# A change to a kernel

A Trainium2 kernel in Tile for eight cores. Each change is traced through the code before it is run; then its result is given, and at the end why.

## The kernel

This version passes the check below.

~~~python
import numpy as np
import ml_dtypes
import concourse.tile as tile
from concourse import bass, mybir
from concourse.libnrt import PhysicalAddress, get_dma_mask_from_physical, logical_to_physical_core_id
from concourse.replica_groups import get_cc_xor_peer_info
AF = mybir.ActivationFunctionType
OP = mybir.AluOpType
BF = mybir.dt.bfloat16
F32 = mybir.dt.float32
U32 = mybir.dt.uint32
POOL = mybir.EngineType.Pool
KW = 1024
VW = 32 * 17
MN, MD, KVW = KW + VW, KW + VW + 512, KW + VW + 1024
ALL = [list(range(8))]
def input_shard_spec():
    return {"L0_attn_hidden_states": (("core_a", "core_b"), None, None)}
def _tables():
    bf = ml_dtypes.bfloat16
    p = np.arange(128)
    tok = 8 * (p % 16) + p // 16
    slope = (1.0 / np.power(2.0, np.arange(1, 33, dtype=np.float32) * (8.0 / 32))).astype(np.float32)
    ex = np.zeros((2, 128, 2, 2, 32, 5), np.float32)
    for h in range(2):
        for t, blk in enumerate((h, 3 - h)):
            pos = (blk * 128 + tok).astype(np.float32)
            ks = pos[:, None] * slope[None, :]
            hi = ks.astype(bf).astype(np.float32)
            mid = (ks - hi).astype(bf).astype(np.float32)
            lo = (ks - hi - mid).astype(bf).astype(np.float32)
            ex[h, :, t, 0, :, 0:3] = 1.0
            ex[h, :, t, 0, :, 3] = -hi
            ex[h, :, t, 1, :, 0] = hi
            ex[h, :, t, 1, :, 1] = mid
            ex[h, :, t, 1, :, 2] = lo
            ex[h, :, t, 1, :, 3:5] = 1.0
    fl = np.zeros((2, 128, 4), np.float32)
    fl[0, :, 1] = 1.0
    fl[1, :, 0] = 1.0
    fl[:, :, 2:4] = np.where(fl[:, :, 0:2] > 0, 0.0, -1e30)
    eye = np.eye(128)
    mkq = np.where(tok[None, :] < tok[:, None], -1e30, 0.0)
    mqg = np.where(8 * np.arange(16)[None, :] > tok[:, None], -1e30, 0.0)
    return ex.reshape(256, 640).astype(bf), fl.reshape(256, 4), np.concatenate([eye, mkq, mqg], 1).astype(bf)
def kernel(tc, ins, outs):
    nc = tc.nc
    x = ins["L0_attn_hidden_states"]
    Wqkv, Wout = ins["L0_attn_Wqkv"], ins["L0_attn_Wout"]
    We, be = ins["L0_ffn_W_e"], ins["L0_ffn_b_e"]
    Wg, bg = ins["L0_ffn_W_gate"], ins["L0_ffn_b_gate"]
    out = outs[0]
    exn, fln, cst = _tables()
    ex_d = nc.inline_tensor(exn, name="alibi_ex")
    fl_d = nc.inline_tensor(fln, name="var_flags")
    cst_d = nc.inline_tensor(cst, name="const_tab")
    nc.scalar.preload_act_table_set("natural_log_exp_and_others")
    pid = nc.partition_id()
    h = pid % 2
    with tc.sbuf_pool(name="const", bufs=1) as cp, tc.sbuf_pool(name="work", bufs=2) as wp, \
            tc.sbuf_pool(name="small", bufs=2) as sp, tc.psum_pool(name="psum", bufs=5) as pp, \
            tc.psum_pool(name="accp", bufs=1) as ap_:
        def T(name, shape, dt=BF, tag=None):
            return cp.tile(shape, dt, name=name, tag=tag or name)
        def ps(shape, dt=F32):
            return pp.tile(shape, dt, name="ps", tag="ps")
        xall = T("xall", [128, 4, 512])
        for k in range(4):
            nc.sync.dma_start(out=xall[:, k, :], in_=x[0, 128 * k:128 * k + 128, :].rearrange("(a b) d -> b a d", b=8))
        cstt = T("cst", [128, 272])
        nc.scalar.dma_start(out=cstt[:], in_=cst_d[:, :])
        ident = cstt[:, 0:128]
        mkq = cstt[:, 128:256]
        mqg = cstt[:, 256:272]
        wg = T("wg", [128, 4, 8])
        nc.scalar.dma_start(out=wg[:], in_=Wg[:, :].rearrange("(c p) e -> p c e", p=128))
        bgt = T("bgt", [128, 8])
        nc.scalar.dma_start(out=bgt[:], in_=bg[:].partition_broadcast(128))
        wn = T("wn", [128, 12, 512])
        we = [T(f"we{e}", [128, 4, 512]) for e in range(8)]
        beb = T("beb", [128, 8, 512])
        won = T("won", [128, 4, 512], tag="xall")
        def load_wn(i):
            nc.sync.dma_start(out=wn[:, 4 * i:4 * i + 4, :],
                              in_=Wqkv[512 * i:512 * i + 512, :].rearrange("(a p) d -> p a d", p=128))
        def load_be(a, b):
            nc.gpsimd.dma_start(out=beb[:, a:b, :].rearrange("p e h -> p (e h)"),
                                in_=be[a:b, :].rearrange("e h -> (e h)").partition_broadcast(128))
        load_wn(1)
        load_be(0, 2)
        for e in range(8):
            nc.sync.dma_start(out=we[e][:], in_=We[e].rearrange("(c p) h -> p c h", p=128))
            if e == 1:
                load_be(2, 8)
            if e in (1, 3):
                load_wn(2 if e == 1 else 0)
        nc.sync.dma_start(out=won[:], in_=Wout[:, :].rearrange("(a p) d -> p a d", p=128))
        fl = T("fl", [128, 4], F32)
        nc.sync.dma_start(out=fl[:], in_=fl_d[bass.ds(h * 128, 128), :])
        ex = T("ex", [128, 4, 32, 5])
        nc.sync.dma_start(out=ex[:].rearrange("p a b c -> p (a b c)"), in_=ex_d[bass.ds(h * 128, 128), :])
        wqb, bqb, wkb = (T(n, [128, 512]) for n in ("wqb", "bqb", "wkb"))
        for d_, n in ((wqb, "L0_attn_q_ln_w"), (bqb, "L0_attn_q_ln_b"), (wkb, "L0_attn_k_ln_w")):
            nc.sync.dma_start(out=d_[:], in_=ins[n][:].partition_broadcast(128))
        ones = T("ones", [128, 128])
        nc.gpsimd.memset(ones[:], 1.0)
        epst = T("eps", [128, 1], F32)
        nc.gpsimd.memset(epst[:], 1e-5)
        zero = T("zero", [128, 512])
        nc.gpsimd.memset(zero[:], 0.0)
        iota_i = T("iota_i", [128, 8], mybir.dt.int32)
        nc.gpsimd.iota(iota_i[:], [[1, 8]], base=0, channel_multiplier=0)
        iota8 = T("iota8", [128, 8], F32)
        nc.gpsimd.tensor_copy(iota8[:], iota_i[:])
        xt = [T(f"x{t}", [128, 512]) for t in range(2)]
        nc.vector.tensor_copy(xt[0][:].unsqueeze(1), xall[:, bass.ds(h, 1), :])
        nc.vector.tensor_copy(xt[1][:].unsqueeze(1), xall[:, bass.ds(3 - h, 1), :])
        strips = {}
        for t in range(2):
            for s in range(2):
                st = T(f"strip{t}{s}", [128, 32, 32])
                nc.gpsimd.memset(st[:].rearrange("p a b -> p (a b)").bitcast(F32), 0.0)
                strips[t, s] = st
        kv = [T(f"kv{t}", [128, KVW]) for t in range(2)]
        for t in range(2):
            nc.gpsimd.memset(kv[t][:, MN:KVW].bitcast(F32), 0.0)
            nc.gpsimd.memset(kv[t][:, KW:KW + VW].rearrange("p (h c) -> p h c", c=17)[:, :, 16:17], 1.0)
        rkv = [T(f"rkv{i}", [128, KVW]) for i in range(2)]
        qT = T("qT", [128, 2, KW])
        def rstd_of(mv, name):
            r = sp.tile([128, 1], F32, name=f"r_{name}")
            nc.scalar.activation(r[:], mv[:, 1:2], AF.Ln, bias=epst[:], scale=1.0)
            nc.scalar.activation(r[:], r[:], AF.Exp, scale=-0.5)
            return r
        def stats(src, name):
            st = sp.tile([128, 6], F32, name=f"st_{name}")
            nc.vector.bn_stats(st[:], src)
            mv = sp.tile([128, 2], F32, name=f"mv_{name}")
            nc.vector.bn_aggr(mv[:], st[:])
            return mv, rstd_of(mv, name)
        def transposed(src, name, ev):
            p = ps([128, 4, 128], BF)
            for c in range(4):
                nc.tensor.transpose(p[:, c, :], src[:, 128 * c:128 * c + 128], ident)
            d = wp.tile([128, 4, 128], BF, name=name)
            ev(d[:], p[:])
            return d
        acopy = lambda o, i: nc.scalar.copy(o, i)
        vcopy = lambda o, i: nc.vector.tensor_copy(o, i)
        def norm(src, mv, r, name):
            xn = wp.tile([128, 512], BF, name=name)
            nc.vector.tensor_scalar(xn[:], src, mv[:, 0:1], r[:], OP.subtract, OP.mult)
            return xn
        def masks(lp, name):
            m8 = sp.tile([128, 8], F32, name=f"m8{name}")
            nc.vector.max(m8[:], lp)
            ix = sp.tile([128, 8], U32, name=f"ix{name}")
            nc.vector.max_index(ix[:], m8[:], lp)
            ixf = sp.tile([128, 2], F32, name=f"ixf{name}")
            nc.vector.tensor_copy(ixf[:], ix[:, 0:2])
            a = sp.tile([128, 8], F32, name=f"ma{name}")
            nc.vector.tensor_scalar(a[:], iota8[:], ixf[:, 0:1], 0.25, OP.is_equal, OP.mult)
            b = sp.tile([128, 8], F32, name=f"mb{name}")
            nc.vector.tensor_scalar(b[:], iota8[:], ixf[:, 1:2], 0.25, OP.is_equal, OP.mult)
            m = sp.tile([128, 8], F32, name=f"mm{name}")
            nc.vector.tensor_tensor(m[:], a[:], b[:], OP.add)
            return m
        def ffn_e(e, t, xnT, m, acc, add):
            p = ps([128, 512])
            for c in range(4):
                nc.tensor.matmul(p[:], xnT[t][:, c, :], we[e][:, c, :], start=c == 0, stop=c == 3)
            z = wp.tile([128, 512], BF, name="ffz", bufs=3)
            nc.vector.tensor_tensor(z[:], p[:], beb[:, e, :], OP.add)
            if e == 0:
                nc.scalar.activation(acc[t][:], z[:], AF.Relu, scale=m[t][:, e:e + 1])
                return None
            r = wp.tile([128, 512], BF, name="ffr", bufs=4)
            nc.scalar.activation(r[:], z[:], AF.Relu, scale=m[t][:, e:e + 1])
            if e < 7:
                add(acc[t][:], acc[t][:], r[:], OP.add)
            return r
        mvs, rs, xnT, msk, acc = [], [], [], [], []
        csp = ps([128, 8])
        for c in range(4):
            nc.tensor.matmul(csp[:], ones[:], wg[:, c, :], start=c == 0, stop=c == 3)
        cs = T("cs", [128, 8], F32)
        nc.vector.tensor_copy(cs[:], csp[:])
        def gate(lps, mv, r, name):
            a = sp.tile([128, 8], F32, name=f"ga{name}")
            nc.vector.tensor_scalar(a[:], cs[:], mv[:, 0:1], None, OP.mult)
            b = sp.tile([128, 8], F32, name=f"gb{name}")
            nc.vector.tensor_tensor(b[:], lps, a[:], OP.subtract)
            l = sp.tile([128, 8], F32, name=f"gl{name}")
            nc.vector.scalar_tensor_tensor(l[:], b[:], r[:], bgt[:], OP.mult, OP.add)
            return masks(l[:], name)
        for t in range(2):
            mv, r = stats(xt[t][:], f"a{t}")
            xT = transposed(xt[t], "xT", acopy)
            lp = ps([128, 8])
            for c in range(4):
                nc.tensor.matmul(lp[:], xT[:, c, :], wg[:, c, :], start=c == 0, stop=c == 3)
            xn = norm(xt[t][:], mv, r, "xn")
            xnT.append(transposed(xn, "xnT", vcopy))
            msk.append(gate(lp[:], mv, r, f"a{t}"))
            acc.append(wp.tile([128, 512], BF, name=f"acc{t}"))
        wqT = T("wqT", [128, 4, 1536])
        woT = T("woT", [128, 4, 512])
        def wtrans(i, ev):
            p = ps([128, 4, 128], BF)
            src = wn[:, i, :] if i < 12 else won[:, i - 12, :]
            for c in range(4):
                nc.tensor.transpose(p[:, c, :], src[:, 128 * c:128 * c + 128], ident)
            ev(wqT[:, :, 128 * i:128 * i + 128] if i < 12 else woT[:, :, 128 * (i - 12):128 * (i - 12) + 128], p[:])
        for i in range(4, 8):
            wtrans(i, acopy if i % 2 else vcopy)
        x1 = [T(f"x1_{t}", [128, 512], F32) for t in range(2)]
        base = [T(f"base{t}", [128, 512], F32, tag=f"qp{t}") for t in range(2)]
        last = [None, None]
        def f1(e, t):
            last[t] = ffn_e(e, t, xnT, msk, acc, nc.gpsimd.tensor_tensor)
            if e == 6:
                nc.gpsimd.tensor_tensor(base[t][:], acc[t][:], xt[t][:], OP.add)
        xT2 = [None, None]
        def ln2(t):
            nc.vector.tensor_tensor(x1[t][:], last[t][:], base[t][:], OP.add)
            st = stats(x1[t][:], f"b{t}")
            return norm(x1[t][:], *st, "xn")
        LEAD = 3
        extra = {3: [8, 9], 4: [10, 11], 5: [0, 1], 6: [2, 3]}
        for e in range(8):
            f1(e, 0)
            if e >= LEAD:
                f1(e - LEAD, 1)
            for i in extra.get(e, []):
                wtrans(i, acopy)
        n0 = ln2(0)
        for e in range(8 - LEAD, 8):
            f1(e, 1)
            if e == 8 - LEAD:
                wtrans(12, acopy)
            if e == 9 - LEAD:
                wtrans(13, acopy)
        xT2[0] = transposed(n0, "xnT", acopy)
        n1 = ln2(1)
        for t in range(2):
            for s in range(2):
                nc.gpsimd.tensor_copy(strips[t, s][:, :, 16:21], ex[:, 2 * t + s, :, :])
        qA = T("qA", [128, 512])
        nc.gpsimd.tensor_tensor(qA[:], wqb[:], wkb[:], OP.mult)
        nc.gpsimd.tensor_scalar(qA[:], qA[:], 0.25, None, OP.mult)
        qB = T("qB", [128, 512])
        nc.gpsimd.tensor_tensor(qB[:], bqb[:], wkb[:], OP.mult)
        nc.gpsimd.tensor_scalar(qB[:], qB[:], 0.25, None, OP.mult)
        us = {}
        def proj(t, s):
            p = ps([128, 512])
            for c in range(4):
                nc.tensor.matmul(p[:], xT2[t][:, c, :], wqT[:, c, 512 * s:512 * s + 512], start=c == 0, stop=c == 3)
            u = wp.tile([128, 512], BF, name="u", bufs=6)
            nc.scalar.copy(u[:], p[:])
            us[t, s] = u
        def kchain(t):
            u = us[t, 1]
            nc.vector.tensor_scalar(u[:], u[:], 8.0, -8.0, OP.min, OP.max)
            mv, r = stats(u[:], f"k{t}")
            st = strips[t, 1]
            nc.vector.tensor_scalar(st[:, :, 0:16], u[:].rearrange("p (h c) -> p h c", c=16), mv[:, 0:1], r[:],
                                    OP.subtract, OP.mult)
        def vchain(t):
            vv = kv[t][:, KW:KW + VW].rearrange("p (h c) -> p h c", c=17)[:, :, 0:16]
            nc.gpsimd.tensor_scalar(vv, us[t, 2][:].rearrange("p (h c) -> p h c", c=16), 8.0, -8.0, OP.min, OP.max)
        def qchain(t):
            u = us[t, 0]
            nc.vector.tensor_scalar(u[:], u[:], 8.0, -8.0, OP.min, OP.max)
            mv, r = stats(u[:], f"q{t}")
            w = wp.tile([128, 512], BF, name="w")
            nc.vector.tensor_scalar(w[:], u[:], mv[:, 0:1], r[:], OP.subtract, OP.mult)
            nc.vector.tensor_tensor(w[:], w[:], qA[:], OP.mult)
            nc.vector.tensor_tensor(strips[t, 0][:, :, 0:16], w[:].rearrange("p (h c) -> p h c", c=16),
                                    qB[:].rearrange("p (h c) -> p h c", c=16), OP.add)
        def strans(t, s, dst, ev):
            p = ps([128, 8, 128], BF)
            sf = strips[t, s][:].rearrange("p a b -> p (a b)")
            for g in range(8):
                nc.tensor.transpose(p[:, g, :], sf[:, 128 * g:128 * g + 128], ident)
            ev(dst, p[:].rearrange("p a b -> p (a b)"))
        def kstats(t):
            k3 = kv[t][:, 0:KW].rearrange("p (g k) -> p g k", g=8)
            st = []
            for n, op in (("x", OP.max), ("n", OP.min)):
                a = wp.tile([128, 8, 64], BF, name="ka")
                nc.vector.tensor_tensor(a[:], k3[:, :, 0:64], k3[:, :, 64:128], op)
                b = wp.tile([128, 8, 32], BF, name="kb")
                nc.vector.tensor_tensor(b[:], a[:, :, 0:32], a[:, :, 32:64], op)
                c_ = sp.tile([128, 8, 16], BF, name=f"kc{n}")
                nc.vector.tensor_tensor(c_[:], b[:, :, 0:16], b[:, :, 16:32], op)
                st.append(c_)
            dn = kv[t][:, MN:MN + 512].rearrange("p (g j k) -> p g j k", g=8, j=4)
            dd = kv[t][:, MD:MD + 512].rearrange("p (g j k) -> p g j k", g=8, j=4)
            for j in range(4):
                r_ = slice(32 * j, 32 * j + 32)
                nc.vector.tensor_tensor(dd[r_, :, j, :], st[0][r_, :, :], st[1][r_, :, :], OP.subtract)
                nc.scalar.copy(dn[r_, :, j, :], st[1][r_, :, :])
        proj(0, 1)
        proj(0, 2)
        kchain(0)
        vchain(0)
        xT2[1] = transposed(n1, "xnT", acopy)
        proj(0, 0)
        strans(0, 1, kv[0][:, 0:KW], acopy)
        proj(1, 1)
        qchain(0)
        proj(1, 2)
        kchain(1)
        vchain(1)
        kstats(0)
        proj(1, 0)
        strans(1, 1, kv[1][:, 0:KW], acopy)
        kstats(1)
        strans(0, 0, qT[:, 0, :], acopy)
        for i in (14, 15):
            wtrans(i, acopy)
        recv = [T(f"recv{t}", [128, 8, 512]) for t in range(2)]
        coll = tc.collective(replica_groups=ALL, shared_outs=[a[:] for a in (*rkv, *recv)], sems=4)
        cc = coll.__enter__()
        if True:
            for arm in tc.SwitchCoreId([POOL], n=128):
                peer = get_cc_xor_peer_info(arm.logical, 1, node_id_4=0)
                par = arm.logical % 2
                for i in range(2):
                    src = kv[0] if i == 0 else kv[1 if par == 1 else 0]
                    cc.remote_dma(rkv[i][:], src[:], remote_sem=cc.sems[i], pid=peer.peer_pid, routing_id=peer.peer_routing_id,
                                  dma_engine_mask=peer.peer_dma_mask)
                n = bin(peer.peer_dma_mask).count("1")
                for i in range(2):
                    cc.wait_inc(cc.sems[i], n, acquire=[rkv[i][:]])
        oacc = [ap_.tile([128, 512], F32, name=f"oacc{t}") for t in range(2)]
        oaccx = ap_.tile([128, 512], F32, name="oaccx")
        for o in (*oacc, oaccx):
            nc.tensor.matmul(o[:], zero[:, 0:128], zero[:], start=True, stop=False, skip_group_check=True)
        vv2 = [T(f"vv{t}", [128, VW]) for t in range(2)]
        for t in range(2):
            nc.vector.tensor_scalar(vv2[t][:], rkv[1][:, KW:KW + VW], fl[:, t:t + 1], None, OP.mult)
        def oslot(t, hh):
            return oacc[t][:, 17 * hh:17 * hh + 17] if hh < 30 else \
                oaccx[:, 17 * (2 * t + hh - 30):17 * (2 * t + hh - 30) + 17]
        K = [kv[0][:, 0:KW], kv[1][:, 0:KW], rkv[0][:, 0:KW], rkv[1][:, 0:KW]]
        V = [kv[0][:, KW:KW + VW], kv[1][:, KW:KW + VW], rkv[0][:, KW:KW + VW]]
        qchain(1)
        strans(1, 0, qT[:, 1, :], acopy)
        def bound(kvt, q_, qp, causal, name):
            p = ps([128, 512])
            if causal:
                nc.tensor.matmul(p[:].rearrange("p (a b) -> p a b", b=16), ident,
                                 mqg.unsqueeze(1).to_broadcast([128, 32, 16]), start=True, stop=False,
                                 skip_group_check=True)
            for a, o in ((q_, MN), (qp[:], MD)):
                for g in range(8):
                    nc.tensor.matmul(p[:, 64 * g:64 * g + 64], a[:, 128 * g:128 * g + 128],
                                     kvt[:, o + 64 * g:o + 64 * g + 64], start=not causal and o == MN and g == 0,
                                     stop=o == MD, skip_group_check=True)
            m = T(f"ub_{name}", [128, 32], F32)
            nc.vector.tensor_reduce(m[:], p[:].rearrange("p (a b) -> p a b", b=16), mybir.AxisListType.X, OP.max)
            return m[:]
        def pos(q_, name):
            qp = T(f"qp{name}", [128, KW])
            nc.vector.tensor_scalar(qp[:], q_, 0.0, None, OP.max)
            return qp
        def shift(t, ms):
            m = ms[0]
            for i, o in enumerate(ms[1:]):
                n = T(f"mc{t}_{i}", [128, 32], F32)
                nc.vector.tensor_tensor(n[:], m, o, OP.max)
                m = n[:]
            nc.vector.tensor_scalar(strips[t, 0][:, :, 20], m, -1.0, 78.0, OP.mult, OP.add)
            strans(t, 0, qM[:, t, :], vcopy)
        qM = T("qM", [128, 2, KW])
        qv0 = T("qv0", [128, KW])
        nc.vector.tensor_copy(qv0[:].unsqueeze(1), qT[:, bass.ds(1 - h, 1), :])
        p0, p1 = pos(qT[:, 0, :], "0"), pos(qT[:, 1, :], "1")
        pv = pos(qv0[:], "v")
        mL = bound(kv[0], qT[:, 0, :], p0, True, "L")
        mM = bound(kv[0], qT[:, 1, :], p1, False, "M")
        mD = bound(kv[1], qT[:, 1, :], p1, True, "D")
        mV = bound(rkv[1], qv0[:], pv, False, "V")
        mVt = []
        for t in range(2):
            n = T(f"mV{t}", [128, 32], F32)
            nc.vector.tensor_scalar(n[:], mV, fl[:, 2 + t:3 + t], None, OP.add)
            mVt.append(n[:])
        shift(0, [mL, mVt[0]])
        mR = bound(rkv[0], qT[:, 1, :], p1, False, "R")
        shift(1, [mM, mD, mR, mVt[1]])
        qv = T("qv", [128, KW])
        nc.vector.tensor_copy(qv[:].unsqueeze(1), qM[:, bass.ds(1 - h, 1), :])
        uL = (K[0], qM[:, 0, :], [(V[0], 0)])
        uD = (K[1], qM[:, 1, :], [(V[1], 1)])
        uM = (K[0], qM[:, 1, :], [(V[0], 1)])
        uR = (K[2], qM[:, 1, :], [(V[2], 1)])
        uV = (K[3], qv[:], [(vv2[0][:], 0), (vv2[1][:], 1)])
        def pair(unit, causal, g0, j0):
            k_, q_, vs = unit
            scs = [ps([128, 4, 128]) for _ in range(2)]
            if causal:
                for sc in scs:
                    nc.tensor.matmul(sc[:], ident, mkq.unsqueeze(1).to_broadcast([128, 4, 128]),
                                     start=True, stop=False, skip_group_check=True)
            for gi in range(4):
                cols = slice(128 * (g0 + gi), 128 * (g0 + gi) + 128)
                for i, sc in enumerate(scs):
                    rows = slice(32 * (j0 + i), 32 * (j0 + i) + 32)
                    nc.tensor.matmul(sc[:, gi, :], k_[rows, cols], q_[rows, cols], start=not causal, stop=True,
                                     skip_group_check=True)
            for i, sc in enumerate(scs):
                p = wp.tile([128, 4, 128], BF, name="prob", bufs=6, tag="prob")
                nc.scalar.activation(p[:], sc[:], AF.Exp)
                for gi in range(4):
                    hh = 4 * (g0 + gi) + j0 + i
                    for v_, t in vs:
                        nc.tensor.matmul(oslot(t, hh), p[:, gi, :], v_[:, 17 * hh:17 * hh + 17],
                                         start=False, stop=False, skip_group_check=True)
        def stage(unit, causal):
            return [lambda g0=g0, j=j: pair(unit, causal, g0, j) for g0 in (0, 4) for j in (0, 2)]
        for f in stage(uL, True) + stage(uV, False):
            f()
        hi_ops = stage(uM, False) + stage(uR, False) + stage(uD, True)
        x2 = [T(f"x2_{t}", [128, 512], F32, tag=f"qp{t}") for t in range(2)]
        ot = [T(f"ot{t}", [128, 512]) for t in range(2)]
        fin = {}
        def attn_out(t, ev):
            at = wp.tile([128, 32, 16], BF, name="at")
            rl = sp.tile([128, 32], F32, name="rl")
            o0 = oacc[t][:, 0:510].rearrange("p (h c) -> p h c", c=17)
            o1 = oaccx[:, 34 * t:34 * t + 34].rearrange("p (h c) -> p h c", c=17)
            nc.vector.reciprocal(rl[:, 0:30], o0[:, :, 16])
            nc.vector.reciprocal(rl[:, 30:32], o1[:, :, 16])
            nc.vector.tensor_tensor(at[:, 0:30, :], o0[:, :, 0:16], rl[:, 0:30].unsqueeze(2).to_broadcast([128, 30, 16]), OP.mult)
            nc.vector.tensor_tensor(at[:, 30:32, :], o1[:, :, 0:16], rl[:, 30:32].unsqueeze(2).to_broadcast([128, 2, 16]), OP.mult)
            atT = transposed(at[:].rearrange("p a b -> p (a b)"), "xT", ev)
            p = ps([128, 512])
            for c in range(4):
                nc.tensor.matmul(p[:], atT[:, c, :], woT[:, c, :], start=c == 0, stop=c == 3)
            nc.vector.tensor_tensor(x2[t][:], p[:], x1[t][:], OP.add)
        def ln3(t, ev):
            mv, r = stats(x2[t][:], f"d{t}")
            xf = wp.tile([128, 512], F32, name="xf")
            nc.vector.tensor_scalar(xf[:], x2[t][:], mv[:, 0:1], r[:], OP.subtract, OP.mult)
            xn = wp.tile([128, 512], BF, name="xn")
            nc.vector.tensor_copy(xn[:], xf[:])
            xl = wp.tile([128, 512], BF, name="xl")
            nc.vector.tensor_tensor(xl[:], xf[:], xn[:], OP.subtract)
            xnT = transposed(xn, "xnT", ev)
            xlT = transposed(xl, "xT", vcopy)
            lp = ps([128, 8])
            for i, a in enumerate((xnT, xlT)):
                for c in range(4):
                    nc.tensor.matmul(lp[:], a[:, c, :], wg[:, c, :], start=i + c == 0, stop=i == 1 and c == 3)
            l = sp.tile([128, 8], F32, name=f"l3{t}")
            nc.vector.tensor_tensor(l[:], lp[:], bgt[:], OP.add)
            fin[t] = (xnT, masks(l[:], f"d{t}"), wp.tile([128, 512], BF, name=f"acc{t}"))
        def ffn2_dve(e, t):
            xnT, m, acc = fin[t]
            p = ps([128, 512])
            for c in range(4):
                nc.tensor.matmul(p[:], xnT[:, c, :], we[e][:, c, :], start=c == 0, stop=c == 3)
            z = wp.tile([128, 512], BF, name="ffz", bufs=3)
            nc.vector.tensor_tensor(z[:], p[:], beb[:, e, :], OP.add)
            r = acc if e == 0 else wp.tile([128, 512], BF, name="ffr", bufs=4)
            nc.vector.tensor_scalar(r[:], z[:], 0.0, m[:, e:e + 1], OP.max, OP.mult)
            if e:
                nc.vector.tensor_tensor(acc[:], acc[:], r[:], OP.add)
        lo_ops = [lambda: attn_out(0, vcopy), lambda: ln3(0, vcopy)] + [lambda e=e: ffn2_dve(e, 0) for e in range(8)]
        for i, f in enumerate(hi_ops):
            f()
            if i >= 1 and lo_ops:
                lo_ops.pop(0)()
        for f in lo_ops:
            f()
        nc.vector.tensor_tensor(ot[0][:], fin[0][2][:], x2[0][:], OP.add)
        attn_out(1, acopy)
        ln3(1, acopy)
        for e in range(8):
            r = ffn_e(e, 1, [None, fin[1][0]], [None, fin[1][1]], [None, fin[1][2]], nc.vector.tensor_tensor)
            if e == 6:
                nc.gpsimd.tensor_tensor(x1[1][:], fin[1][2][:], x2[1][:], OP.add)
        nc.vector.tensor_tensor(ot[1][:], r[:], x1[1][:], OP.add)
        if True:
            for arm in tc.SwitchCoreId([POOL], n=128):
                base = arm.logical - arm.logical % 8
                rank = arm.logical % 8
                dst = logical_to_physical_core_id(base, 0)
                pa0 = PhysicalAddress.from_phys(dst)
                if rank:
                    mask = get_dma_mask_from_physical(logical_to_physical_core_id(arm.logical, 0), dst)
                    for t in range(2):
                        cc.remote_dma(recv[t][:, rank, :], ot[t][:], remote_sem=cc.sems[2 + t], pid=pa0.pnc,
                                      routing_id=pa0.rid, dma_engine_mask=mask)
                else:
                    n = sum(bin(get_dma_mask_from_physical(logical_to_physical_core_id(base + k, 0), dst)).count("1")
                            for k in range(1, 8))
                    for t in range(2):
                        cc.wait_inc(cc.sems[2 + t], n, acquire=[recv[t][:]])
        coll.__exit__(None, None, None)
        first = pid == 0
        for t in range(2):
            for r_ in range(8):
                blk = r_ % 2 if t == 0 else 3 - r_ % 2
                q = nc.sync if r_ % 2 else nc.scalar
                q.dma_start(out=out[r_ // 2, 128 * blk:128 * blk + 128, :].rearrange("(a b) d -> b a d", b=8),
                            in_=recv[t][:, r_, :] if r_ else ot[t][:], cond=first)
~~~

## The check

Each version is built for the chip and then run in the instruction-level simulator with its race detector on. The run must end, and the outputs must be finite and agree with the reference within bounds. A version can fail by a data race, a semaphore race, a deadlock, NaN or inf, wrong values, a read of memory that it has not written, or a refusal by the build. The simulator fills memory that was never written with NaN and refuses most reads of bytes that still belong to an earlier tile. Tile gives a tile its slot at its first write; tiles of one tag take their slots in the order in which the code first writes them, while other ready work may be reordered; a deadlock over slots is found when the kernel is built.

## Change 1, to the kernel above

~~~diff
--- before.py
+++ after.py
@@ -19,7 +19,7 @@
 def _tables():
     bf = ml_dtypes.bfloat16
     p = np.arange(128)
-    tok = 8 * (p % 16) + p // 16
+    tok = p
     slope = (1.0 / np.power(2.0, np.arange(1, 33, dtype=np.float32) * (8.0 / 32))).astype(np.float32)
     ex = np.zeros((2, 128, 2, 2, 32, 5), np.float32)
     for h in range(2):
@@ -65,8 +65,7 @@
         def ps(shape, dt=F32):
             return pp.tile(shape, dt, name="ps", tag="ps")
         xall = T("xall", [128, 4, 512])
-        for k in range(4):
-            nc.sync.dma_start(out=xall[:, k, :], in_=x[0, 128 * k:128 * k + 128, :].rearrange("(a b) d -> b a d", b=8))
+        nc.sync.dma_start(out=xall[:], in_=x[0].rearrange("(k p) d -> p k d", p=128))
         cstt = T("cst", [128, 272])
         nc.scalar.dma_start(out=cstt[:], in_=cst_d[:, :])
         ident = cstt[:, 0:128]
@@ -83,25 +82,22 @@
         def load_wn(i):
             nc.sync.dma_start(out=wn[:, 4 * i:4 * i + 4, :],
                               in_=Wqkv[512 * i:512 * i + 512, :].rearrange("(a p) d -> p a d", p=128))
-        def load_be(a, b):
-            nc.gpsimd.dma_start(out=beb[:, a:b, :].rearrange("p e h -> p (e h)"),
-                                in_=be[a:b, :].rearrange("e h -> (e h)").partition_broadcast(128))
+        rows = T("rows", [1, 5, 512], tag="recv1")
+        for i, n in enumerate(("L0_attn_q_ln_w", "L0_attn_q_ln_b", "L0_attn_k_ln_w")):
+            nc.gpsimd.dma_start(out=rows[:, i, :], in_=ins[n][:].unsqueeze(0))
+        berow = T("berow", [1, 8, 512], tag="recv0")
+        nc.scalar.dma_start(out=berow[:], in_=be[:, :].unsqueeze(0))
+        fl = T("fl", [128, 4], F32)
+        ex = T("ex", [128, 4, 32, 5])
         load_wn(1)
-        load_be(0, 2)
         for e in range(8):
             nc.sync.dma_start(out=we[e][:], in_=We[e].rearrange("(c p) h -> p c h", p=128))
-            if e == 1:
-                load_be(2, 8)
             if e in (1, 3):
                 load_wn(2 if e == 1 else 0)
+            if e == 4:
+                nc.sync.dma_start(out=ex[:].rearrange("p a b c -> p (a b c)"), in_=ex_d[bass.ds(h * 128, 128), :])
+                nc.sync.dma_start(out=fl[:], in_=fl_d[bass.ds(h * 128, 128), :])
         nc.sync.dma_start(out=won[:], in_=Wout[:, :].rearrange("(a p) d -> p a d", p=128))
-        fl = T("fl", [128, 4], F32)
-        nc.sync.dma_start(out=fl[:], in_=fl_d[bass.ds(h * 128, 128), :])
-        ex = T("ex", [128, 4, 32, 5])
-        nc.sync.dma_start(out=ex[:].rearrange("p a b c -> p (a b c)"), in_=ex_d[bass.ds(h * 128, 128), :])
-        wqb, bqb, wkb = (T(n, [128, 512]) for n in ("wqb", "bqb", "wkb"))
-        for d_, n in ((wqb, "L0_attn_q_ln_w"), (bqb, "L0_attn_q_ln_b"), (wkb, "L0_attn_k_ln_w")):
-            nc.sync.dma_start(out=d_[:], in_=ins[n][:].partition_broadcast(128))
         ones = T("ones", [128, 128])
         nc.gpsimd.memset(ones[:], 1.0)
         epst = T("eps", [128, 1], F32)
@@ -179,6 +175,14 @@
             if e < 7:
                 add(acc[t][:], acc[t][:], r[:], OP.add)
             return r
+        ab = rows[:, 3:5, :]
+        for i in range(2):
+            nc.vector.scalar_tensor_tensor(ab[:, i, :], rows[:, i, :], 0.25, rows[:, 2, :], OP.mult, OP.mult)
+        qA, qB = T("qA", [128, 512]), T("qB", [128, 512])
+        def spread(dst, src, ev):
+            p = ps([128, 512])
+            nc.tensor.matmul(p[:], ones[0:1, :], src, start=True, stop=True)
+            ev(dst, p[:])
         mvs, rs, xnT, msk, acc = [], [], [], [], []
         csp = ps([128, 8])
         for c in range(4):
@@ -213,13 +217,14 @@
             ev(wqT[:, :, 128 * i:128 * i + 128] if i < 12 else woT[:, :, 128 * (i - 12):128 * (i - 12) + 128], p[:])
         for i in range(4, 8):
             wtrans(i, acopy if i % 2 else vcopy)
+            spread(beb[:, i - 4, :], berow[:, i - 4, :], acopy)
         x1 = [T(f"x1_{t}", [128, 512], F32) for t in range(2)]
         base = [T(f"base{t}", [128, 512], F32, tag=f"qp{t}") for t in range(2)]
         last = [None, None]
         def f1(e, t):
-            last[t] = ffn_e(e, t, xnT, msk, acc, nc.gpsimd.tensor_tensor)
+            last[t] = ffn_e(e, t, xnT, msk, acc, nc.gpsimd.tensor_tensor if e < 4 else nc.vector.tensor_tensor)
             if e == 6:
-                nc.gpsimd.tensor_tensor(base[t][:], acc[t][:], xt[t][:], OP.add)
+                nc.vector.tensor_tensor(base[t][:], acc[t][:], xt[t][:], OP.add)
         xT2 = [None, None]
         def ln2(t):
             nc.vector.tensor_tensor(x1[t][:], last[t][:], base[t][:], OP.add)
@@ -231,11 +236,16 @@
             f1(e, 0)
             if e >= LEAD:
                 f1(e - LEAD, 1)
+            if e < 4:
+                spread(beb[:, e + 4, :], berow[:, e + 4, :], acopy)
             for i in extra.get(e, []):
                 wtrans(i, acopy)
         n0 = ln2(0)
         for e in range(8 - LEAD, 8):
             f1(e, 1)
+            if e == 7:
+                spread(qA[:], ab[:, 0, :], acopy)
+                spread(qB[:], ab[:, 1, :], acopy)
             if e == 8 - LEAD:
                 wtrans(12, acopy)
             if e == 9 - LEAD:
@@ -245,12 +255,6 @@
         for t in range(2):
             for s in range(2):
                 nc.gpsimd.tensor_copy(strips[t, s][:, :, 16:21], ex[:, 2 * t + s, :, :])
-        qA = T("qA", [128, 512])
-        nc.gpsimd.tensor_tensor(qA[:], wqb[:], wkb[:], OP.mult)
-        nc.gpsimd.tensor_scalar(qA[:], qA[:], 0.25, None, OP.mult)
-        qB = T("qB", [128, 512])
-        nc.gpsimd.tensor_tensor(qB[:], bqb[:], wkb[:], OP.mult)
-        nc.gpsimd.tensor_scalar(qB[:], qB[:], 0.25, None, OP.mult)
         us = {}
         def proj(t, s):
             p = ps([128, 512])
@@ -268,7 +272,7 @@
                                     OP.subtract, OP.mult)
         def vchain(t):
             vv = kv[t][:, KW:KW + VW].rearrange("p (h c) -> p h c", c=17)[:, :, 0:16]
-            nc.gpsimd.tensor_scalar(vv, us[t, 2][:].rearrange("p (h c) -> p h c", c=16), 8.0, -8.0, OP.min, OP.max)
+            nc.vector.tensor_scalar(vv, us[t, 2][:].rearrange("p (h c) -> p h c", c=16), 8.0, -8.0, OP.min, OP.max)
         def qchain(t):
             u = us[t, 0]
             nc.vector.tensor_scalar(u[:], u[:], 8.0, -8.0, OP.min, OP.max)
@@ -283,7 +287,10 @@
             sf = strips[t, s][:].rearrange("p a b -> p (a b)")
             for g in range(8):
                 nc.tensor.transpose(p[:, g, :], sf[:, 128 * g:128 * g + 128], ident)
-            ev(dst, p[:].rearrange("p a b -> p (a b)"))
+            if s:
+                ev(dst.rearrange("p (g b a) -> p g a b", g=8, b=8), p[:].rearrange("p g (a b) -> p g a b", b=8))
+            else:
+                ev(dst, p[:].rearrange("p a b -> p (a b)"))
         def kstats(t):
             k3 = kv[t][:, 0:KW].rearrange("p (g k) -> p g k", g=8)
             st = []
@@ -333,14 +340,11 @@
                                   dma_engine_mask=peer.peer_dma_mask)
                 n = bin(peer.peer_dma_mask).count("1")
                 for i in range(2):
-                    cc.wait_inc(cc.sems[i], n, acquire=[rkv[i][:]])
+                    cc.wait_inc(cc.sems[i], n, acquire=[rkv[i][:]], expected_ns=2500 + 1600 * i)
         oacc = [ap_.tile([128, 512], F32, name=f"oacc{t}") for t in range(2)]
         oaccx = ap_.tile([128, 512], F32, name="oaccx")
         for o in (*oacc, oaccx):
             nc.tensor.matmul(o[:], zero[:, 0:128], zero[:], start=True, stop=False, skip_group_check=True)
-        vv2 = [T(f"vv{t}", [128, VW]) for t in range(2)]
-        for t in range(2):
-            nc.vector.tensor_scalar(vv2[t][:], rkv[1][:, KW:KW + VW], fl[:, t:t + 1], None, OP.mult)
         def oslot(t, hh):
             return oacc[t][:, 17 * hh:17 * hh + 17] if hh < 30 else \
                 oaccx[:, 17 * (2 * t + hh - 30):17 * (2 * t + hh - 30) + 17]
@@ -393,6 +397,9 @@
         shift(1, [mM, mD, mR, mVt[1]])
         qv = T("qv", [128, KW])
         nc.vector.tensor_copy(qv[:].unsqueeze(1), qM[:, bass.ds(1 - h, 1), :])
+        vv2 = [T(f"vv{t}", [128, VW]) for t in range(2)]
+        for t in range(2):
+            nc.vector.tensor_scalar(vv2[t][:], rkv[1][:, KW:KW + VW], fl[:, t:t + 1], None, OP.mult)
         uL = (K[0], qM[:, 0, :], [(V[0], 0)])
         uD = (K[1], qM[:, 1, :], [(V[1], 1)])
         uM = (K[0], qM[:, 1, :], [(V[0], 1)])
@@ -409,7 +416,7 @@
                 cols = slice(128 * (g0 + gi), 128 * (g0 + gi) + 128)
                 for i, sc in enumerate(scs):
                     rows = slice(32 * (j0 + i), 32 * (j0 + i) + 32)
-                    nc.tensor.matmul(sc[:, gi, :], k_[rows, cols], q_[rows, cols], start=not causal, stop=True,
+                    nc.tensor.matmul(sc[:, gi, :], k_[rows, cols].rearrange("p (b a) -> p a b", b=8), q_[rows, cols], start=not causal, stop=True,
                                      skip_group_check=True)
             for i, sc in enumerate(scs):
                 p = wp.tile([128, 4, 128], BF, name="prob", bufs=6, tag="prob")
@@ -425,7 +432,28 @@
             f()
         hi_ops = stage(uM, False) + stage(uR, False) + stage(uD, True)
         x2 = [T(f"x2_{t}", [128, 512], F32, tag=f"qp{t}") for t in range(2)]
-        ot = [T(f"ot{t}", [128, 512]) for t in range(2)]
+        ot = [recv[t][:, 0, :] for t in range(2)]
+        def gather(t):
+            for arm in tc.SwitchCoreId([POOL], n=128):
+                base = arm.logical - arm.logical % 8
+                rank = arm.logical % 8
+                dst = logical_to_physical_core_id(base, 0)
+                pa0 = PhysicalAddress.from_phys(dst)
+                if rank:
+                    mask = get_dma_mask_from_physical(logical_to_physical_core_id(arm.logical, 0), dst)
+                    cc.remote_dma(recv[t][:, rank, :], ot[t], remote_sem=cc.sems[2 + t], pid=pa0.pnc,
+                                  routing_id=pa0.rid, dma_engine_mask=mask)
+                else:
+                    n = sum(bin(get_dma_mask_from_physical(logical_to_physical_core_id(base + k, 0), dst)).count("1")
+                            for k in range(1, 8))
+                    cc.wait_inc(cc.sems[2 + t], n, acquire=[recv[t][:]], expected_ns=3000)
+        def store(t):
+            r4 = recv[t][:].rearrange("p (b h) d -> p b h d", h=2)
+            for hh in range(2):
+                blk = hh if t == 0 else 3 - hh
+                nc.sync.dma_start(
+                    out=out[:, 128 * blk:128 * blk + 128, :].rearrange("n p d -> p n d"),
+                    in_=r4[:, :, hh, :], cond=pid == 0)
         fin = {}
         def attn_out(t, ev):
             at = wp.tile([128, 32, 16], BF, name="at")
@@ -476,35 +504,16 @@
                 lo_ops.pop(0)()
         for f in lo_ops:
             f()
-        nc.vector.tensor_tensor(ot[0][:], fin[0][2][:], x2[0][:], OP.add)
+        nc.vector.tensor_tensor(ot[0], fin[0][2][:], x2[0][:], OP.add)
+        gather(0)
         attn_out(1, acopy)
         ln3(1, acopy)
         for e in range(8):
             r = ffn_e(e, 1, [None, fin[1][0]], [None, fin[1][1]], [None, fin[1][2]], nc.vector.tensor_tensor)
             if e == 6:
                 nc.gpsimd.tensor_tensor(x1[1][:], fin[1][2][:], x2[1][:], OP.add)
-        nc.vector.tensor_tensor(ot[1][:], r[:], x1[1][:], OP.add)
-        if True:
-            for arm in tc.SwitchCoreId([POOL], n=128):
-                base = arm.logical - arm.logical % 8
-                rank = arm.logical % 8
-                dst = logical_to_physical_core_id(base, 0)
-                pa0 = PhysicalAddress.from_phys(dst)
-                if rank:
-                    mask = get_dma_mask_from_physical(logical_to_physical_core_id(arm.logical, 0), dst)
-                    for t in range(2):
-                        cc.remote_dma(recv[t][:, rank, :], ot[t][:], remote_sem=cc.sems[2 + t], pid=pa0.pnc,
-                                      routing_id=pa0.rid, dma_engine_mask=mask)
-                else:
-                    n = sum(bin(get_dma_mask_from_physical(logical_to_physical_core_id(base + k, 0), dst)).count("1")
-                            for k in range(1, 8))
-                    for t in range(2):
-                        cc.wait_inc(cc.sems[2 + t], n, acquire=[recv[t][:]])
+        nc.vector.tensor_tensor(ot[1], r[:], x1[1][:], OP.add)
+        gather(1)
         coll.__exit__(None, None, None)
-        first = pid == 0
-        for t in range(2):
-            for r_ in range(8):
-                blk = r_ % 2 if t == 0 else 3 - r_ % 2
-                q = nc.sync if r_ % 2 else nc.scalar
-                q.dma_start(out=out[r_ // 2, 128 * blk:128 * blk + 128, :].rearrange("(a b) d -> b a d", b=8),
-                            in_=recv[t][:, r_, :] if r_ else ot[t][:], cond=first)
+        store(0)
+        store(1)
~~~

### Trace

1. Hunks in order.
 - `tok = p`: alters the `ex`, `mkq` and `mqg` tables.
 - `xall`: four permuted loads become one with partition = token.
 - `load_be`, `wqb`, `bqb` and `wkb` go. `rows` [1,5,512] (tag `recv1`) and `berow` [1,8,512] (tag `recv0`) come. `fl` and `ex` load at e == 4.
 - `ab`, `qA`, `qB` and `spread`: K=1 matmuls through tag `ps`.
 - `spread` calls fill `beb` 0..3, then 4..7, then `qA` and `qB`.
 - `f1`: adds for e >= 4 and `base` move to the vector engine; `vchain` moves too.
 - `strans`: K evacuation is permuted; `pair`: the stationary K is read through a permuted view.
 - `expected_ns` on waits; `vv2` moves later.
 - `ot` becomes `recv[t][:, 0, :]`; `gather(t)` is split in two; `store(t)` replaces 16 stores by 4.

2. Is the token order consistent? The old partition 16b+a held token 8a+b. Now partition p holds token p, since `"(k p) d -> p k d"` puts token 128k+p at [p,k]. `pos = blk*128 + tok` follows it. `mkq[k,q]` is -1e30 where q < k, which is causal. `mqg[q,a]` is -1e30 where 8a > q, so it needs group a to hold tokens 8a..8a+7.

3. Do the groups still hold those tokens? `kstats` folds columns 64, 32, 16, so group a is the set of columns a, a+16, ..., a+112. The K transpose gives columns in token order; `ev(dst.rearrange("p (g b a) -> p g a b", g=8, b=8), p[:].rearrange("p g (a b) -> p g a b", b=8))` sends token 8a+b to column 16b+a. Token 0 goes to column 0, token 1 to 16, token 7 to 112, token 8 to 1, token 127 (a=15, b=7) to 127. Group 0 is tokens 0..7, as `mqg` needs. Both sides have shape [128,8,16,8]: three free dims, within the 4-D operand form.

4. Does the score matmul undo it? `k_[rows, cols].rearrange("p (b a) -> p a b", b=8)` reads column 16b+a at position 8a+b: position 1 reads column 16 (token 1), position 9 reads 17 (token 9). Score partition = token, which matches the V rows and `mkq`. All four K's pass through `strans(t, 1, ...)`, `rkv` being copies of `kv`, and all go through `pair`. Queries use s=0, the plain branch, in token order everywhere, so `bound` (query as stationary) gives partition = query token.

5. Is that stationary operand legal? It has 32 partitions from dim 0, then steps 1x16 and 16x8: 128 columns, bf16. The Trainium skill says later dims are element steps along the partition; it states no ban on a two-dim free pattern here, and the furthest offset is 15+112=127, inside the slice. A builder test on the rank of the operand is not visible; this remains a residual risk.

6. Are `rows` and `berow` written before read? Three SWDGE loads fill rows 0..2; `scalar_tensor_tensor(ab[:, i, :], rows[:, i, :], 0.25, rows[:, 2, :], ...)` reads 0,1,2 and writes 3,4. All operands start at partition 0. The value is w*k*0.25 rounded to bf16; the old one rounded w*k and then scaled by a power of two, which is equal. `berow` moves from the GpSimd queue to the scalar queue, which cannot cast. Is `be` bf16? Its sibling `bg` is already loaded to a bf16 tile on the scalar queue and `We` on sync; the drawn dtype of `be` itself is not printed, so this closes only by likeness.

7. `spread`: `ones[0:1, :]` is [1,128] and `src` [1,512], output [128,512] fp32, exactly 2048 bytes, one bank, start and stop both true. It yields 1.0 times the row on each partition, exact after the bf16 copy. `ones` is set by a GpSimd memset earlier in program order.
 First trip: i=4 fills `beb[0]`; i=7 fills `beb[3]`; loop e=0 fills `beb[4]`, e=3 fills `beb[7]`. First reads: `f1(0,0)` reads `beb[0]`, `f1(4,0)` reads `beb[4]`, `f1(7,0)` reads `beb[7]`. All are written earlier in program order. `qA` and `qB` are filled at e == 7 of the second loop, before `qchain(0)`. No line still reads `wqb`, `bqb` or `wkb`.

8. Can the `ps` slots cycle? Five slots plus three accumulators make eight banks. Each `spread` tile is evacuated by one scalar copy that waits on nothing later, so it frees without needing a later `ps` tile. No cycle.

9. Engine moves: acc at e=0 comes from the scalar engine, e=1..3 from GpSimd, e=4..6 from the vector engine, with Tile tracking each same-tile dependency. `base` reads `acc` after e == 6. `vchain` on the vector engine has legal bf16 SBUF operands, and writes channels 0..15 of 17, leaving the ones column. `fl` and `ex` are loaded before `vv2`, `mVt` and the strip copies read them. `vv2` now stands after `qv` and still before `uV`; `rkv[1]` is acquired before that.

10. Slot sharing: `rows` and `recv1` use one bufs=1 slot, `berow` and `recv0` another. Last reads: `berow[:, 7, :]` at e == 3, `ab[:, 1, :]` at the last trip of the second loop. Both precede `tc.collective` in the code. Could another core write into core 0's `recv` while it still reads `rows`? Shared outs are named at `shared_outs=[... *rkv, *recv]`, and a collective has ready signals that its peers wait for; a slot cannot pass to `recv` until the earlier tile's release. The body of that handshake is not printed. Neither `rows` nor `berow` waits for anything later, so no slot deadlock.

11. `ot` inside `recv`: on core 0 the vector engine writes [:,0,:] while peers write [:,rank,:], rank 1..7. Offsets per partition are 0..1023 bytes against 1024..8191: disjoint. On core 0 `wait_inc(..., acquire=[recv[t][:]])` also covers slot 0, but follows the `ot` write in program order, so it waits for it; remote data do not touch slot 0. On other cores `recv[t][:, 0, :]` is only a source, and no peer sends to them in `gather`. A builder rule against local writes to a shared out is not visible.

12. Semaphores: `cc.sems[2]` takes only t=0 increments and `cc.sems[3]` only t=1; each wait count n is the sum of mask bits for k=1..7, as each of the seven sends is made once. Now core 0's Pool stops in `gather(0)` before its `x1[1]` addition at e == 6. Do peers need core 0 past that point? Their `ot[0]` depends on the pair exchange, whose send by core 0 lies earlier on Pool. So they send, and the wait ends. `gather(1)` follows likewise. No cycle.

13. Stores: `"p (b h) d -> p b h d"` with h=2 gives rank 2b+h. For rank 5 (b=2, h=1): t=0 goes to batch 2 block 1, t=1 to block 2, the blocks core 5 took (h and 3-h). `out[:, 128*blk..., :]` as [128,4,512] matches `r4[:, :, hh, :]`. Four DMAs, disjoint blocks 0..3. They run under `pid == 0`, after `coll.__exit__`, and core 0's reads follow the acquire.

14. Space: three 1 KiB rows and two 1 KiB `ot` tiles go and the new tiles share existing slots, so SBUF use falls.

15. Weighing: the permutation, coverage, counts and orders close. The riskiest new access is the reuse of `recv` slots by `rows`, `berow` and `ot`; the `shared_outs` line with the release rule closes the first two, the column split the third. Residual doubt lies in unseen builder checks: the two-dim stationary view and the shared-out handling. The forecast is a pass.

Verdict before the run: it passes the check (chance of passing: 76 in 100).

### Result

The version was refused by the build.

~~~text
AssertionError: matmul: the stationary operand (lhsT) lowers to [[2592, 32], [1, 16], [16, 8]], which must be a [K, M] pattern with exactly one free dimension (got 3 dims including the partition dim); slice or rearrange lhsT so its free dims merge (the compiler back end: "RHS AP can only have one free dimension")
~~~

## Trying a fix

The build refuses a matmul whose `lhsT` has two free dims. Row step 2592 is `KVW` (1024+544+1024) and 32 is `rows`; [1, 16] and [16, 8] are a and b of `k_[rows, cols].rearrange("p (b a) -> p a b", b=8)` in `pair`. Steps 1x16 and 16x8 cannot merge, so the changed line set it off. It is needed because `strans` stores token 8a+b at column 16b+a, while V and `mkq` have token on the partition. A repair must give `pair` one contiguous K slice in token order and still give `mqg` groups of tokens 8a..8a+7. Permuting V would mean crossing partitions; folding each eight adjacent columns in `kstats` does not. The other stationary operands are single slices.

~~~diff
--- before.py
+++ after.py
@@ -288,18 +288,15 @@
             for g in range(8):
                 nc.tensor.transpose(p[:, g, :], sf[:, 128 * g:128 * g + 128], ident)
-            if s:
-                ev(dst.rearrange("p (g b a) -> p g a b", g=8, b=8), p[:].rearrange("p g (a b) -> p g a b", b=8))
-            else:
-                ev(dst, p[:].rearrange("p a b -> p (a b)"))
+            ev(dst, p[:].rearrange("p a b -> p (a b)"))
         def kstats(t):
-            k3 = kv[t][:, 0:KW].rearrange("p (g k) -> p g k", g=8)
+            k3 = kv[t][:, 0:KW].rearrange("p (c b) -> p c b", b=8)
             st = []
             for n, op in (("x", OP.max), ("n", OP.min)):
-                a = wp.tile([128, 8, 64], BF, name="ka")
-                nc.vector.tensor_tensor(a[:], k3[:, :, 0:64], k3[:, :, 64:128], op)
-                b = wp.tile([128, 8, 32], BF, name="kb")
-                nc.vector.tensor_tensor(b[:], a[:, :, 0:32], a[:, :, 32:64], op)
+                a = wp.tile([128, 128, 4], BF, name="ka")
+                nc.vector.tensor_tensor(a[:], k3[:, :, 0:4], k3[:, :, 4:8], op)
+                b = wp.tile([128, 128, 2], BF, name="kb")
+                nc.vector.tensor_tensor(b[:], a[:, :, 0:2], a[:, :, 2:4], op)
                 c_ = sp.tile([128, 8, 16], BF, name=f"kc{n}")
-                nc.vector.tensor_tensor(c_[:], b[:, :, 0:16], b[:, :, 16:32], op)
+                nc.vector.tensor_tensor(c_[:].rearrange("p g k -> p (g k)"), b[:, :, 0], b[:, :, 1], op)
                 st.append(c_)
             dn = kv[t][:, MN:MN + 512].rearrange("p (g j k) -> p g j k", g=8, j=4)
@@ -417,5 +414,5 @@
                 for i, sc in enumerate(scs):
                     rows = slice(32 * (j0 + i), 32 * (j0 + i) + 32)
-                    nc.tensor.matmul(sc[:, gi, :], k_[rows, cols].rearrange("p (b a) -> p a b", b=8), q_[rows, cols], start=not causal, stop=True,
+                    nc.tensor.matmul(sc[:, gi, :], k_[rows, cols], q_[rows, cols], start=not causal, stop=True,
                                      skip_group_check=True)
             for i, sc in enumerate(scs):
~~~

`k_[rows, cols]` is 32 partitions by 128 adjacent columns, one free dim, with score partition = token. The folds 8 to 4 to 2 to 1 send columns 8a..8a+7 of each 128 to entry a, as `mqg` needs; `ka` and `kb` keep 1024 and 512 bytes per partition. Maximum and minimum do not depend on order. What remains is a fault this refusal hid: shared-out handling of `recv`, the `rows` and `berow` slots, or the dtype of `be`. Chance of passing: 77 in 100.

The patched version passed the check.

The run confirms that one contiguous K slice with adjacent-column folds builds and agrees; the patched version was not run on a chip. It cures the fault for the check, giving up the permuted K columns. "A repair must give `pair` one contiguous K slice in token order" is false: group order served in the first kernel. "Permuting V would mean crossing partitions" holds for finished V; upstream, the columns of `xT2` could be permuted before `proj`.

## Why change 1 failed

The build's rule, which its message ascribes to the compiler back end, is that outside `perf_mode=DoubleRow` a stationary operand has one free dimension. Two free dims merge only if the outer step equals the inner step times the inner count; here that would be 128, and the outer step is 1. Before the change the operand was the plain slice `k_[rows, cols]`: the loads of `xall` had already put keys in group order, and V, `mkq` and the tables followed the same `tok`.

On a chip. The build refuses this version, so no program exists and nothing reaches a chip.

The trace in hindsight. Step 5 is the wrong step. It wrote down the exact pattern, "steps 1x16 and 16x8", then argued from "later dims are element steps along the partition" and left a rank test as "a residual risk". That sentence of the Trainium skill concerns an operand's partitions; it grants no rank to the stationary operand. The test left undone was whether the two dims merge. The first kernel's two-dim matmul inputs, such as `mkq.unsqueeze(1).to_broadcast([128, 4, 128])`, are all moving operands, and its stationary ones are single contiguous runs. Step 15 then ranked the reuse of `recv` above this access; the patched version keeps that reuse and passed.

Steps 11 and 12 also err: here `cc.wait_inc`, without `block_collective=True`, executes nothing, so Pool does not stop in `gather(0)`, and the wait itself does not wait for the `ot` write. Later accesses of the acquired `recv[t]` wait for the count.

To carry over. When a change puts a rearranged view into a matmul's stationary (lhsT) operand, write out its free [step, count] pairs and check that they merge into one dimension; a multi-dim moving operand elsewhere in the kernel is no evidence for it.
